# A change to a kernel

A Trainium2 kernel in raw Bass. Each change is traced through the code before it is run; then its result is given, and at the end why.

## The inputs

From the reference program:

~~~python
kernel_name = 'mk_decoder_postln_d1_seqx_r8_e1b203'
~~~

The reference program's inputs, by name, type and shape:

~~~text
x: float32 [1, 1024, 128]
ctx_1024: float32 [1, 6404, 128]
mask_SxS2_ik0: int32 [1024, 6404]
L0_attn_Wq: float32 [128, 128]
L0_attn_bq: float32 [128]
L0_attn_Wk: float32 [128, 8]
L0_attn_bk: float32 [8]
L0_attn_Wv: float32 [128, 8]
L0_attn_bv: float32 [8]
L0_attn_Wo: float32 [128, 128]
L0_attn_bo: float32 [128]
L0_xattn_Wq: float32 [128, 128]
L0_xattn_bq: float32 [128]
L0_xattn_Wk: float32 [128, 128]
L0_xattn_bk: float32 [128]
L0_xattn_Wv: float32 [128, 128]
L0_xattn_bv: float32 [128]
L0_xattn_Wo: float32 [128, 128]
L0_xattn_bo: float32 [128]
L0_ffn_router_w: float32 [8, 128]
L0_ffn_router_b: float32 [8]
L0_ffn_expert_w: float32 [8, 128, 128]
L0_ffn_expert_b: float32 [8, 128]
~~~

## The kernel

This version passes the check below. Parts that the changes do not touch are left out, as marked.

~~~python
from contextlib import ExitStack
from functools import partial
import concourse.bass as bass
from concourse import mybir
F32 = mybir.dt.float32
BF16 = mybir.dt.bfloat16
I32 = mybir.dt.int32
U8 = mybir.dt.uint8
ALU = mybir.AluOpType
ACT = mybir.ActivationFunctionType
AX = mybir.AxisListType
ds = bass.ds
P = 128
D = 128
Q = 1024
QT = Q // P
HEADS = 16
DH = D // HEADS
GH = 2
NG = HEADS // GH
KEYS = 6404
PAIR = 256
NP = -(-KEYS // PAIR)
# ... lines 24 to 27 left out
MIN_PAIRS = 3
SPLIT = 3
SROWS = SPLIT * SPLIT * DH
PEN = SROWS
MAXROW = SROWS + 1
KR = MAXROW + SPLIT
CH = GH * PAIR // P
NBANK = GH * QT * PAIR // 512
E = 8
# ... lines 37 to 39 left out
VW = DH + 1
def decoder_layer(nc, t, out):
    ctx = ExitStack()
    with ctx:
        def sb(name, shape, dt=F32):
            return ctx.enter_context(nc.sbuf_tensor(name, shape, dt))
# ... lines 46 to 52 left out
        xT = sb("xT", [P, Q])
        wq_s, wo_s = sb("wq_s", [P, D]), sb("wo_s", [P, D])
        wq_x, wk_x, wv_x, wo_x = (sb(n, [P, D]) for n in ("wq_x", "wk_x", "wv_x", "wo_x"))
        wk_s, wv_s = sb("wk_s", [P, DH]), sb("wv_s", [P, DH])
        bq_s, bq_x, bk_x = sb("bq_s", [P, 1]), sb("bq_x", [P, 1]), sb("bk_x", [P, 1])
        bk_s = sb("bk_s", [DH, 1])
        bv_s = sb("bv_s", [P, DH])
        bv_x = sb("bv_x", [P, D])
        bo = sb("bo", [P, D])
        ident = sb("ident", [P, P])
        penI = sb("penI", [P, P], BF16)
        ones = sb("ones", [P, P], BF16)
        zrow = sb("zrow", [P, 512], BF16)
        Qs = sb("Qs", [P, HEADS, Q], BF16)
        Kself = sb("Kself", [P, Q], BF16)
        Kx = sb("Kx", [P, 3, GH, KPAD], BF16)
        prob = sb("prob", [P, CH, Q])
        Vs = sb("Vs", [P, Q // P, VW])
        Vx = sb("Vx", [P, NB, HEADS, VW])
        vst = sb("vst", [P, 2, GH, VW])
        real = sb("real", [P, NB])
        ctxs = sb("ctxs", [P, PAIR])
        kf = sb("kf", [P, PAIR])
        kr = sb("kr", [P, PAIR])
        vf = sb("vf", [P, 2, D])
        kp = sb("kp", [P, SPLIT, PAIR], BF16)
        gint = sb("gint", [P, QT, PAIR], I32)
        grow = sb("grow", [P, QT, PAIR], BF16)
        gcol = sb("gcol", [P, QT, PAIR], BF16)
        mx = sb("mx", [P, 2, GH * QT])
        mxt = sb("mxt", [P, GH * QT])
        negm = sb("negm", [GH * QT, P])
        negr = sb("negr", [GH * QT, P])
        mxp = sb("mxp", [GH * QT, SPLIT, P], BF16)
        osb = sb("osb", [P, 512])
        rden = sb("rden", [P, 4, 2 * GH])
        attn = sb("attn", [P, QT, D])
        cnt = sb("cnt", [P, NB])
        lp = sb("lp", [P, 2 * NB], BF16)
        sm = sb("sm", [P, 2, NP])
        down = sb("down", [P, NP])
        steer = sb("steer", [1, 4], I32)
        sc1 = sb("sc1", [P, 8])
        penr = sb("penr", [NB, P], BF16)
        stat = sb("stat", [P, QT, 6])
        mv = sb("mv", [P, QT, 2])
        rstd = sb("rstd", [P, QT])
        eps = sb("eps", [P, 1])
        lg = sb("lg", [P, 6, QT, E])
        rsm = sb("rsm", [P, 4, QT])
# ... lines 103 to 113 stand in the diff
        maskI = [Kx[:, b, :, :].rearrange("p h k -> p (h k)").bitcast(I32) for b in range(2)]
        dead8 = Kx[:, 2, 0, 0:KPAD // 2].bitcast(U8)
        acc8 = Kx[:, 2, 0, KPAD // 2:KPAD].bitcast(U8)
        acc = Kx[:, 2, 1, :]
        we = Kx[:, 0, :, :].rearrange("p h k -> p (h k)")[:, 0:2 * E * D].bitcast(F32) \
            .rearrange("p (e o) -> p e o", e=E)
        qd = dram("qd", [SPLIT, D, Q], BF16)
        ksd = dram("ksd", [SPLIT * DH, Q], BF16)
        kd = dram("kd", [HEADS, SPLIT * DH, KPAD], BF16)
        tail = dram("tail", [1 + SPLIT, KPAD], BF16)
        ST = [ps(f"ST{n}", [P, Q]) for n in range(2)]
        SR_BANK = (0, 1, 2, 0, 1, 2, 0, 1)
        SR_BACK = (2, 2, 4, 3, 3, 3, 3, 3)
        SR = [ps(f"SR{n}", [P, 512]) for n in range(2)]
        O = ps("O", [P, 512])
# ... lines 129 to 144 stand in the diff
        block = ctx.enter_context(nc.Block())
        def kstack(a, g, rows, hh, start, size):
            if a == "s":
                return Kself[0:rows, ds(start, size)]
            return Kx[0:rows, g % 3, hh, ds(start, size)]
        def loop(eng, start, end):
            if isinstance(end, int):
                yield from range(start, end)
            else:
                with eng.Fori(start, end) as i:
                    yield i
        def at(eng, value):
            return value if isinstance(value, int) else eng.snap(value)
        def wait_count(eng, semaphore, value):
            eng.wait_ge(semaphore, value)
            eng.sem_inc(S("passed"), 1)
        def pe_attention(pe, a, n, n1, general):
            rows_r = SROWS if a == "s" else SROWS + 1
            def row_bank(g, U, i, j):
                pe.wait_ge(S(a + "_row_free"), U * NBANK + (j + 3 - SR_BACK[j]))
                hh = j // (NBANK // GH)
                for r in range(2):
                    qt = 2 * (j % (NBANK // GH)) + r
                    o = SR[SR_BANK[j]][:, r * PAIR:(r + 1) * PAIR]
                    mm = nc.tensor.matmul(o, Qs[0:rows_r, GH * g + hh, qt * P:(qt + 1) * P],
                                          kstack(a, g, rows_r, hh, i * PAIR, PAIR),
                                          start=True, stop=not general, skip_group_check=True)
                    if general:
                        mm = nc.tensor.matmul(o, penI[:, :], grow[:, qt, :], start=False, stop=True,
                                              skip_group_check=True)
                mm.then_inc(S(a + "_row_ready"), 1)
# ... lines 176 to 181 left out
            def column(g, T, i, c):
                b, hh = c // GH, c % GH
# ... lines 184 to 186 left out
                for half in range(2):
                    mm = nc.tensor.matmul(ST[c % 2][:, half * 512:(half + 1) * 512],
                                          kstack(a, g, KR, hh, i * PAIR + b * P, P),
                                          Qs[0:KR, GH * g + hh, half * 512:(half + 1) * 512],
                                          start=True, stop=not general, skip_group_check=True)
                    if general:
                        for qt in range(4 * half, 4 * half + 4):
                            mm = nc.tensor.matmul(ST[c % 2][:, qt * P:(qt + 1) * P],
# ... lines 195 to 197 left out
                mm.then_inc(S(a + "_col_ready"), 1)
                if general and c == CH - 1:
                    pe.drain().then_inc(S("gcol_free"), 1)
            def values(T, i, b, back=0):
                pe.wait_ge(S(a + "_exp"), T * CH + (GH * b + GH + 2 - CH * back))
                if a == "x":
                    pe.wait_ge(S("v_staged"), T * 2 + (b + 1 - 2 * back))
                for hh in range(GH):
                    for half in range(2):
                        r = 32 * (2 * hh + half)
                        v = Vs[:, 2 * i + b, :] if a == "s" else vst[:, b, hh, :]
                        mm = nc.tensor.matmul(O[r:r + VW, :], v,
                                              prob[:, GH * b + hh, half * 512:(half + 1) * 512],
                                              start=False, stop=False, skip_group_check=True)
                mm.then_inc(S(a + "_pv"), 1)
            def clear_o(g):
                if g:
                    pe.wait_ge(S(a + "_o_copied"), g)
                nc.tensor.matmul(O[:, :], zrow[:, 0:P], zrow[:, :], start=True, stop=False,
                                 skip_group_check=True)
            def max_turn(g):
                pe.wait_ge(S(a + "_mx"), n1 * (g + 1))
# ... lines 220 to 223 left out
                nc.tensor.transpose(M[0:GH * QT, 0:P], mx[:, g % 2, :], ident[:, :]) \
                    .then_inc(S(a + "_mx_turned"), 1)
            def o_turn(g):
                pe.wait_ge(S(a + "_o_copied"), g + 1)
                pe.wait_ge(S(a + "_mx_copied"), min(g + 2, NG))
                if g:
                    pe.wait_ge(S(a + "_normed"), g)
                for t_ in range(4):
                    mm = nc.tensor.transpose(M[:, t_ * P:(t_ + 1) * P], osb[:, t_ * P:(t_ + 1) * P],
# ... lines 233 to 238 stand in the diff
            row_begin(0)
            for j in range(NBANK):
                row_bank(0, 0, 0, j)
            row_end()
# ... lines 243 to 255 left out
            def step(g, T, i, rg, ri, first=False, last=False):
# ... lines 257 to 266 left out
                if first:
                    rows(1), before(), rows(2)
                    pe.wait_ge(S(f"{a}_max_in{g % 2}"), 16 * SPLIT * (g // 2 + 1))
# ... lines 270 to 300 left out
        def act_attention(act, a, n):
            def step(T):
                for c in range(CH):
                    act.wait_ge(S(a + "_col_ready"), T * CH + (c + 1))
                    if c % GH == 0:
                        act.wait_ge(S(a + "_pv"), T * 2 + (c // GH + 1))
                    nc.scalar.activation(prob[:, c, :], ST[c % 2][:, :], ACT.Exp).then_inc(S(a + "_exp"), 1)
            def copy_o(g):
# ... lines 309 to 311 left out
                nc.scalar.copy(osb[:, :], O[:, :]).then_inc(S(a + "_o_copied"), 1)
# ... lines 313 to 320 left out
        def dve_attention(dve, a, n, n1):
# ... lines 322 to 334 left out
            def split_max(g):
                def chain(ins):
                    parts[0] += 1
                    ins.then_inc(S(a + "_mx_chain"), 1)
                    dve.wait_ge(S(a + "_mx_chain"), parts[0])
                dve.wait_ge(S(a + "_mx_turned"), g + 1)
                if g:
                    dve.wait_ge(S(f"{a}_max_in{(g - 1) % 2}"), 16 * SPLIT * ((g - 1) // 2 + 1))
# ... lines 343 to 351 left out
            def normalise(g):
                dve.wait_ge(S(a + "_o_turned"), g + 1)
                o = M[:, :].rearrange("p (t h f r) -> p t h f r", t=4, h=GH, f=2)
                nc.vector.reciprocal(rden[:, :, :], M[:, :].rearrange("p (t s r) -> p t s r", t=4, s=4)
                                     [:, :, :, DH]).then_inc(S(a + "_rden"), 1)
                dve.wait_ge(S(a + "_rden"), g + 1)
                rd = rden[:, :, :].rearrange("p t (h f) -> p t h f", h=GH)
                for hh in range(GH):
                    for half in range(2):
                        h0 = (GH * g + hh) * DH
                        ins = nc.vector.tensor_tensor(
                            attn[:, 4 * half:4 * half + 4, h0:h0 + DH], o[:, :, hh, half, 0:DH],
                            rd[:, :, hh, half].unsqueeze(2).to_broadcast([P, 4, DH]), ALU.mult)
                ins.then_inc(S(a + "_normed"), 1)
            dve.sem_inc(S(a + "_row_free"), 2)
# ... lines 367 to 374 left out
            for g in range(NG):
                T0 = at(dve, n * g)
                done = at(dve, n1 * (g + 1))
                if g + 1 < NG:
                    row_later(g + 1, at(dve, T0 + n + 1), done + 1)
                if g:
                    normalise(g - 1)
                if g + 1 < NG:
                    for i in loop(dve, 1, n1):
                        row_later(g + 1, at(dve, T0 + n + 1 + i), done + 1 + i)
# ... lines 385 to 391 left out
        def sp_max_rows(sp, a, g):
            sp.wait_ge(S(a + "_mx_parts"), g + 1)
            for k in range(SPLIT):
                sp.dma_start(Qs[MAXROW + k:MAXROW + k + 1, GH * g:GH * (g + 1), :]
                             .rearrange("o h (t f) -> o (h t) f", f=P),
                             mxp[:, k, :]).then_inc(S(f"{a}_max_in{g % 2}"), 16)
        def split3(e, src, rest, parts, chain):
            chain(e.tensor_copy(parts[0], src))
            chain(e.tensor_tensor(rest, src, parts[0], ALU.subtract))
            chain(e.tensor_copy(parts[1], rest))
            chain(e.tensor_tensor(src, rest, parts[1], ALU.subtract))
            chain(e.tensor_copy(parts[2], src))
        def chainer(eng, name):
            n_ = [0]
            def chain(ins):
                n_[0] += 1
                ins.then_inc(S(name), 1)
                eng.wait_ge(S(name), n_[0])
            return chain
        @block.sync
        def _(sp):
# ... lines 413 to 428 stand in the diff
            load(bv_x[:, :], t["bv_x"].rearrange("(o f) -> o f", o=1).to_broadcast([P, D]), "in_w")
            load(wr[:, :], t["wr"], "in_w")
# ... lines 431 to 458 stand in the diff
            p0 = sp.snap(sp.value_load(steer[0:1, 0:1], min_val=0, max_val=NP - MIN_PAIRS))
# ... lines 460 to 476 stand in the diff
                with sp.Fori(0, n) as i:
                    p = sp.snap(nc.s_assert_within(p0 + i, 0, NP - 1))
                    for k in range(SPLIT):
                        sp.dma_start(Kx[k * SPLIT * DH:(k + 1) * SPLIT * DH, g % 3, :, ds(i * PAIR, PAIR)],
                                     kd[GH * g:GH * (g + 1), :, ds(i * PAIR, PAIR)].rearrange("h r k -> r h k")) \
                            .then_inc(S(f"kx_in{g % 3}"), 16)
                    sp.dma_start(Kx[PEN:KR, g % 3, :, ds(i * PAIR, PAIR)],
                                 tail[:, ds(p * PAIR, PAIR)].rearrange("r (o k) -> r o k", o=1)
                                 .to_broadcast([1 + SPLIT, GH, PAIR])) \
                        .then_inc(S(f"kx_in{g % 3}"), 16)
# ... lines 487 to 499 stand in the diff
            sp.wait_ge(S("stored"), 16 * QT)
        @block.gpsimd
        def _(pool):
            g_ = nc.gpsimd
            g_.memset(ident[:, :], 0.0).then_inc(S("cst0"), 1)
            g_.memset(penI[:, :], 0.0).then_inc(S("cst0"), 1)
            g_.memset(real[:, :], 1.0).then_inc(S("cst0"), 1)
            pool.wait_ge(S("cst0"), 3)
            g_.affine_select(out=ident[:, :], in_=ident[:, :], compare_op=ALU.not_equal, fill=1.0, base=0,
                             pattern=[[-1, P]], channel_multiplier=1).then_inc(S("cst"), 1)
            g_.affine_select(out=penI[:, :], in_=penI[:, :], compare_op=ALU.not_equal, fill=PENALTY, base=0,
                             pattern=[[-1, P]], channel_multiplier=1).then_inc(S("cst"), 1)
            g_.affine_select(out=real[:, :], in_=real[:, :], compare_op=ALU.is_ge, fill=0.0, base=-FRONT,
                             pattern=[[P, NB]], channel_multiplier=1).then_inc(S("cst"), 1)
# ... lines 514 to 527 stand in the diff
                pool.wait_ge(S(f"mask_in{q % 2}"), 16 * (q // 2 + 1))
                dst = acc8 if q == 0 else dead8
                for c in range(4):
                    w = slice(c * half, (c + 1) * half)
                    g_.tensor_scalar(dst[:, w], maskI[q % 2][:, w], 0.0, None, ALU.is_equal) \
                        .then_inc(S("mask_used"), 1)
                pool.wait_ge(S("mask_used"), 4 * (q + 1))
                if q:
                    g_.tensor_tensor(acc8.bitcast(I32), acc8.bitcast(I32), dead8.bitcast(I32), ALU.add) \
                        .then_inc(S("mask_added"), 1)
                    pool.wait_ge(S("mask_added"), q)
                if q + 2 < QT:
                    load_mask(q + 2)
            g_.tensor_copy(acc[:, :], acc8).then_inc(S("mask_counts"), 1)
            pool.wait_ge(S("steered"), 1)
# ... lines 543 to 558 stand in the diff
                               .rearrange("p o h d -> p (o h) d")).then_inc(S("v_staged"), 1)
            def gen_fetch(dst, view, U, i):
                wait_count(pool, S(view + "_free"), U + 1)
                pool.dma_start(gint[:, :, :], t["mask"].rearrange("(t p) k -> p t k", p=P)
                               [:, :, ds(i * PAIR, PAIR)]).then_inc(S(view + "_in"), 16)
                wait_count(pool, S(view + "_in"), U * 16 + 16)
                g_.tensor_scalar(dst[:, :, :], gint[:, :, :], 0.0, None, ALU.is_equal) \
                    .then_inc(S(view + "_ready"), 1)
                wait_count(pool, S(view + "_ready"), U + 1)
            def stream(gen):
                if gen:
                    pool.sem_inc(S("grow_free"), 1)
                    pool.sem_inc(S("gcol_free"), 1)
                    with pool.Fori(0, n) as i:
                        gen_fetch(grow, "grow", i, i)
                    gen_fetch(grow, "grow", n, 0)
                def step(g, T, i, gr, ir):
                    if gen:
                        gen_fetch(gcol, "gcol", T, i)
                        if gr < NG:
                            gen_fetch(grow, "grow", pool.snap(T + n + 1), ir)
                    stage_v(g, T, i, 0)
                    stage_v(g, T, i, 1)
                for g in range(NG):
                    T0 = at(pool, n * g)
                    with pool.Fori(0, n1) as i:
                        step(g, pool.snap(T0 + i), i, g + 1, i + 1)
                    step(g, pool.snap(T0 + n1), n1, g + 2, 0)
            wait_count(pool, S("vx_made"), n * 4)
            with pool.If(general == 1):
                stream(True)
# ... lines 590 to 598 stand in the diff
        @block.vector
        def _(dve):
# ... lines 601 to 607 stand in the diff
                dve.wait_ge(S("in_x" if a == "s" else "in_w"), 16 * (7 if a == "s" else 14))
                ch(v.tensor_scalar(qf, ST[0][:, :], bq[:, 0:1], SCALE, ALU.add, ALU.mult))
                n_ = [0]
                def c2(ins):
                    n_[0] += 1
# ... lines 613 to 637 stand in the diff
                                    ALU.subtract, ALU.mult).then_inc(S(a + "_x"), 1)
                dve.wait_ge(S(a + "_xT"), 1)
                v.tensor_copy(xT[:, :], ST[0][:, :]).then_inc(S(a + "_xT_copied"), 1)
            dve.wait_ge(S("counted"), 1)
            ch(v.tensor_copy(cnt[:, :], M[:, 0:NB]))
            ch(v.tensor_scalar(lp[:, 0:NB], cnt[:, :], float(Q), None, ALU.is_lt))
            v.scalar_tensor_tensor(out=lp[:, NB:2 * NB], in0=cnt[:, :], scalar=0.0, in1=lp[:, 0:NB],
                                   op0=ALU.is_gt, op1=ALU.mult).then_inc(S("flags"), 1)
            dve.wait_ge(S("flag_sums"), 1)
# ... lines 647 to 653 stand in the diff
            ch(v.tensor_scalar(sc1[:, 4:5], sc1[:, 1:2], 0.0, None, ALU.is_gt))
            ch(v.tensor_tensor(sc1[:, 5:6], sc1[:, 3:4], sc1[:, 4:5], ALU.max))
            ch(v.tensor_scalar(sc1[:, 6:7], sc1[:, 5:6], float(NP), None, ALU.mult))
            ch(v.tensor_tensor(sc1[:, 6:7], sc1[:, 6:7], sc1[:, 2:3], ALU.max))
            ch(v.tensor_scalar(sc1[:, 6:7], sc1[:, 6:7], float(MIN_PAIRS), None, ALU.max))
            ch(v.tensor_scalar(sc1[:, 7:8], sc1[:, 6:7], -1.0, float(NP), ALU.mult, ALU.add))
            ch(v.tensor_copy(steer[0:1, 0:1], sc1[0:1, 7:8]))
            ch(v.tensor_copy(steer[0:1, 1:2], sc1[0:1, 6:7]))
            ch(v.tensor_scalar(steer[0:1, 3:4], sc1[0:1, 6:7], -1.0, None, ALU.add))
            v.tensor_copy(steer[0:1, 2:3], sc1[0:1, 5:6]).then_inc(S("steered"), 1)
            ch(v.tensor_scalar(sc1[:, 0:1], sc1[:, 5:6], -PENALTY, PENALTY, ALU.mult, ALU.add))
            v.tensor_scalar(penr[:, :], M[0:NB, 192:192 + P], float(Q), sc1[0:NB, 0:1], ALU.is_equal,
                            ALU.mult).then_inc(S("pen_made"), 1)
            dve.wait_ge(S("pen_made"), 1)
            n = dve.snap(dve.value_load(steer[0:1, 1:2], min_val=MIN_PAIRS, max_val=NP))
            n1 = dve.snap(dve.value_load(steer[0:1, 3:4], min_val=MIN_PAIRS - 1, max_val=NP - 1))
# ... lines 670 to 676 stand in the diff
                    blk = dve.snap(nc.s_assert_within((p0 + i) * 2 + b, 0, NB - 1))
                    dst = Vx[:, ds(i * 2 + b, 1), :, :].rearrange("p o h d -> p (o h) d")
                    v.tensor_tensor(vf[:, b, :], ST[1][:, b * D:(b + 1) * D], bv_x[:, :], ALU.add) \
                        .then_inc(S("vf_made"), 1)
                    dve.wait_ge(S("vf_made"), i * 2 + (b + 1))
                    v.tensor_scalar(dst[:, :, 0:DH], vf[:, b, :].rearrange("p (h d) -> p h d", d=DH),
# ... lines 683 to 691 stand in the diff
            L = M[:, 0:QT * E].rearrange("p (t e) -> p t e", e=E)
            def bc(a):
                return a.unsqueeze(2).to_broadcast([P, QT, E])
            ch(v.tensor_tensor(lg[:, 0], L, br[:, :].unsqueeze(1).to_broadcast([P, QT, E]), ALU.add))
            ch(v.tensor_reduce(rsm[:, 0, :], lg[:, 0], AX.X, ALU.max))
            ch(v.tensor_tensor(lg[:, 1], lg[:, 0], bc(rsm[:, 0, :]), ALU.subtract))
            v.tensor_tensor(lg[:, 3], lg[:, 0], bc(rsm[:, 0, :]), ALU.is_equal).then_inc(S("shifted"), 1)
            dve.wait_ge(S("shifted"), 1)
            ch(v.tensor_tensor(lg[:, 3], lg[:, 3], down[:, NP - E:NP].unsqueeze(1).to_broadcast([P, QT, E]), ALU.mult))
            ch(v.tensor_reduce(rsm[:, 1, :], lg[:, 3], AX.X, ALU.max))
            ch(v.tensor_tensor(lg[:, 4], lg[:, 3], bc(rsm[:, 1, :]), ALU.is_equal))
            dve.wait_ge(S("router_exp"), 1)
# ... lines 704 to 723 stand in the diff
                                ALU.subtract, ALU.mult).then_inc(S("out_done"), 1)
        @block.scalar
# ... lines 726 to 733 stand in the diff
            std("s")
            act.wait_ge(S("steered"), 1)
            n = act.snap(act.value_load(steer[0:1, 1:2], min_val=MIN_PAIRS, max_val=NP))
            act.preload_act_table(ACT.Exp)
            act.sem_inc(S("x_exp"), 2)
            act_attention(act, "x", n)
# ... lines 740 to 768 stand in the diff
            pe.sem_inc(S("s_pv"), 2)
            pe_attention(pe, "s", SELF_PAIRS, SELF_PAIRS - 1, False)
            pe.wait_ge(S("s_normed"), NG)
            pe.wait_ge(S("mask_counts"), 1)
            for j in range(NB):
                mm = mmul(M[:, j:j + 1], acc[:, j * P:(j + 1) * P], ones[:, 0:1], start=True, stop=True)
            mm.then_inc(S("counted"), 1)
            pe.wait_ge(S("flags"), 1)
            mmul(M[:, 64:64 + 2 * NB], ones[:, :], lp[:, :], start=True, stop=True)
            nc.tensor.transpose(M[0:NB, 192:192 + P], cnt[:, :], ident[:, :]).then_inc(S("flag_sums"), 1)
            pe.wait_ge(S("steered"), 1)
# ... lines 780 to 785 stand in the diff
                mmul(ST[0][:, 0:PAIR], wk_x[:, :], ctxs[:, :], start=True, stop=True).then_inc(S("x_k_ready"), 1)
                for b in range(2):
                    mm = mmul(ST[1][:, b * D:(b + 1) * D], ctxs[:, b * P:(b + 1) * P], wv_x[:, :],
                              start=True, stop=True)
                mm.then_inc(S("x_v_ready"), 1)
            def project_out(a, w):
# ... lines 792 to 794 left out
                for q in range(QT):
                    mm = nc.tensor.transpose(ST[0][:, q * P:(q + 1) * P], attn[:, q, :], ident[:, :])
                mm.then_inc(S(a + "_aT"), 1)
                pe.wait_ge(S(a + "_aT_copied"), 1)
                for q in range(QT):
                    mm = mmul(ST[1][:, q * D:(q + 1) * D], aT[:, q * P:(q + 1) * P], w[:, :], start=True, stop=True)
                    if q % 4 == 3:
                        mm.then_inc(S(a + "_y"), 1)
                pe.wait_ge(S(a + "_x"), QT)
                for q in range(QT):
                    mm = nc.tensor.transpose(ST[0][:, q * P:(q + 1) * P], x[:, q, :], ident[:, :])
                mm.then_inc(S(a + "_xT"), 1)
# ... lines 807 to 813 stand in the diff
                pe_attention(pe, "x", n, n1, True)
            with pe.Else():
                pe_attention(pe, "x", n, n1, False)
            project_out("x", wo_x)
# ... lines 818 to 837 stand in the diff
    from concourse.bass_utils import run_bass_kernel_spmd
    a = {k: np.asarray(v) for k, v in inputs.items()}
    x, c = a["x"][0], a["ctx_1024"][0]
    front = lambda m: np.concatenate([np.zeros((m.shape[0], FRONT), m.dtype), m], 1)
    laid = {
        "x": x, "xT": x.T, "ctxT": front(c.T), "mask": front(a["mask_SxS2_ik0"]),
        "wq_s": a["L0_attn_Wq"], "wk_s": a["L0_attn_Wk"], "wv_s": a["L0_attn_Wv"], "wo_s": a["L0_attn_Wo"],
        "bq_s": a["L0_attn_bq"], "bk_s": a["L0_attn_bk"], "bv_s": a["L0_attn_bv"], "bo_s": a["L0_attn_bo"],
        "wq_x": a["L0_xattn_Wq"].T, "wk_x": a["L0_xattn_Wk"].T, "wv_x": a["L0_xattn_Wv"].T,
        "wo_x": a["L0_xattn_Wo"].T,
        "bq_x": a["L0_xattn_bq"], "bk_x": a["L0_xattn_bk"], "bv_x": a["L0_xattn_bv"], "bo_x": a["L0_xattn_bo"],
        "wr": a["L0_ffn_router_w"].T, "br": a["L0_ffn_router_b"],
        "we": a["L0_ffn_expert_w"].transpose(2, 0, 1).reshape(D, E * D), "be": a["L0_ffn_expert_b"],
        "countdown": np.arange(NP, 0, -1).astype(np.float32),
# ... lines 852 to 858 left out
    out = nc.dram_tensor("out_0", (Q, D), F32, kind="ExternalOutput").ap()
    decoder_layer(nc, t, out)
    r = run_bass_kernel_spmd(nc, [arrays], core_ids=[0])
    return r.results[0]["out_0"].reshape(1, Q, D)
~~~

## The check

Each version is built for the chip and then run in the instruction-level simulator with its race detector on. The run must end, and the outputs must be finite and agree with the reference within bounds. A version can fail by a data race, a semaphore race, a deadlock, NaN or inf, wrong values, a read of memory that it has not written, or a refusal by the build. The simulator fills memory that was never written with NaN and refuses most reads of bytes that still belong to an earlier tile. The race detector takes semaphore waits and drains, with what follows from them, as order. Queue order serves between TensorE's matmuls and transposes, except in the row-tile case below; on another engine it does not order a compute instruction's write after an earlier compute instruction's read, whatever the distance. It also counts as data races, when nothing orders them, two engines on one PSUM bank and 32-partition quadrant, reads included; two matmuls from different row tiles of one tiling mode into one bank and quadrant; and two Pool instructions in which different Q7 cores both read or both write the same 16 partitions, the cores being counted from each operand's start partition. A wait on an engine's compute instruction covers its earlier compute instructions. Most reads of SBUF or PSUM bytes last written under another tensor's name are refused, padding included.

## Change 1, to the kernel above

~~~diff
--- before.py
+++ after.py
@@ -103,11 +103,10 @@
         wr = sb("wr", [P, E])
         br = sb("br", [P, E])
         be = sb("be", [E, D])
-        coefT = sb("coefT", [E, P])
         qf, qr = prob[:, 0, :], prob[:, 1, :]
         qp = prob[:, 2:4, :].bitcast(BF16)[:, :, :].rearrange("p a q -> p (a q)")[:, 0:SPLIT * Q] \
             .rearrange("p (a q) -> p a q", a=SPLIT)
-        aT = prob[:, 0, :]
+        aT, coefT = prob[:, 0, :], prob[0:E, 1, :]
         kp8 = [m_[0:DH, h * 4:h * 4 + 4, :].rearrange("p a b -> p (a b)") for m_, h in ((grow, 0), (grow, 1), (gcol, 0))]
         kf8 = gint[0:DH, 0:4, :].rearrange("p a b -> p (a b)").bitcast(F32)
         kr8 = gint[0:DH, 4:8, :].rearrange("p a b -> p (a b)").bitcast(F32)
@@ -129,16 +128,16 @@
         M = ps("M", [P, 512])
         SR.append(M)
         sems = {n_: sem(n_) for n_ in (
-            "in_x in_w cst0 cst q_out k_out k_in krow s_k_ready s_k_ev s_k_parts s_v_ready vs_ones vs_made "
+            "in_x in_r bo_added in_w cst0 cst q_out k_out k_in krow s_k_ready s_k_ev s_k_parts s_v_ready vs_ones vs_made "
             "mask_in0 mask_in1 mask_used mask_added mask_counts counted flags flag_sums steered pen_made "
             "ctx_in x_k_ready x_k_ev x_k_parts kd_out x_v_ready vf_made vx_made kx_in0 kx_in1 kx_in2 "
             "v_staged grow_in grow_ready grow_free gcol_in gcol_ready gcol_free dve_chain "
-            "passed bo2 logits shifted router_exp coef coefT coefT_copied y_all y_bias f_res f_var f_std "
+            "passed we_in logits shifted router_exp coef coefT coefT_copied y_all y_bias f_sum f_res f_stats f_var f_std "
             "out_done stored").split()}
         for a_ in "sx":
-            for n_ in ("q_ready q_parts q_in row_ready row_free mx mx_turned mx_copied mx_chain mx_parts "
+            for n_ in ("q_ready q_parts q_in0 q_in row_ready row_free mx mx_turned mx_copied mx_chain mx_parts "
                        "max_in0 max_in1 col_ready exp pv o_copied o_turned rden normed aT aT_copied y res "
-                       "var std x xT xT_copied").split():
+                       "stats var std x xT xT_copied").split():
                 sems[f"{a_}_{n_}"] = sem(f"{a_}_{n_}")
         def S(name):
             return sems[name]
@@ -233,6 +232,8 @@
                                              ident[:, :])
                 mm.then_inc(S(a + "_o_turned"), 1)
             def loaded(g):
+                if g == 1:
+                    pe.wait_ge(S(a + "_q_in"), 16 * 9)
                 if a == "x":
                     pe.wait_ge(S(f"kx_in{g % 3}"), n * (4 * 16 * (g // 3 + 1)))
             loaded(0)
@@ -413,16 +414,36 @@
             def load(dst, src, name):
                 sp.dma_start(dst, src).then_inc(S(name), 16)
             load(xT[:, :], t["xT"], "in_x")
-            load(wq_s[:, :], t["wq_s"], "in_x")
-            load(wk_s[:, :], t["wk_s"], "in_x")
-            load(wv_s[:, :], t["wv_s"], "in_x")
-            load(bq_s[:, :], t["bq_s"].rearrange("(p o) -> p o", o=1), "in_x")
-            load(bk_s[:, :], t["bk_s"].rearrange("(p o) -> p o", o=1), "in_x")
-            load(bv_s[:, :], t["bv_s"].rearrange("(o f) -> o f", o=1).to_broadcast([P, DH]), "in_x")
-            load(x[:, :, :], t["x"].rearrange("(t p) d -> p t d", p=P), "in_w")
-            load(wo_s[:, :], t["wo_s"], "in_w")
-            load(bo[:, :], t["bo_s"].rearrange("(o f) -> o f", o=1).to_broadcast([P, D]), "in_w")
-            for n_, b_ in (("wq_x", wq_x), ("wk_x", wk_x), ("wv_x", wv_x), ("wo_x", wo_x)):
+            load(x[:, :, :], t["x"].rearrange("(t p) d -> p t d", p=P), "in_r")
+            load(bo[:, :], t["bo_s"].rearrange("(o f) -> o f", o=1).to_broadcast([P, D]), "in_r")
+            sp.wait_ge(S("cst"), 7)
+            load(Qs[PEN:PEN + 1, :, :].rearrange("o h q -> o (h q)"), ones[:, :], "krow")
+            for h in range(2):
+                load(Kself[PEN:PEN + 1, h * 512:(h + 1) * 512], zrow[0:1, :], "krow")
+            def stack_q(a, beside=None):
+                base = {"s": 0, "x": 1}[a]
+                for k in range(SPLIT):
+                    sp.wait_ge(S(a + "_q_parts"), 2 * k + 1)
+                    load(qd[k], qp[:, k, :], "q_out")
+                if beside:
+                    beside()
+                sp.wait_ge(S("q_out"), 48 * (base + 1))
+                for name, h0, h1 in (("_q_in0", 0, GH), ("_q_in", GH, HEADS)):
+                    for k in range(SPLIT):
+                        for b in range(SPLIT):
+                            r = (k * SPLIT + b) * DH
+                            load(Qs[r:r + DH, h0:h1, :],
+                                 qd[k].rearrange("(h d) q -> d h q", d=DH)[:, h0:h1, :], a + name)
+                    if name == "_q_in0" and a == "s":
+                        sp.wait_ge(S("k_out"), 48)
+                        for k in range(SPLIT):
+                            load(Kself[k * SPLIT * DH:(k + 1) * SPLIT * DH, :], ksd[:, :], "k_in")
+            def k_out():
+                sp.wait_ge(S("s_k_parts"), 5)
+                for b in range(SPLIT):
+                    load(ksd[b * DH:(b + 1) * DH, :], kp8[b], "k_out")
+            stack_q("s", k_out)
+            for n_, b_ in (("wo_s", wo_s), ("wq_x", wq_x), ("wk_x", wk_x), ("wv_x", wv_x), ("wo_x", wo_x)):
                 load(b_[:, :], t[n_], "in_w")
             load(bq_x[:, :], t["bq_x"].rearrange("(p o) -> p o", o=1), "in_w")
             load(bk_x[:, :], t["bk_x"].rearrange("(p o) -> p o", o=1), "in_w")
@@ -431,28 +452,10 @@
             load(br[:, :], t["br"].rearrange("(o f) -> o f", o=1).to_broadcast([P, E]), "in_w")
             load(be[:, :], t["be"], "in_w")
             load(down[:, :], t["countdown"].rearrange("(o f) -> o f", o=1).to_broadcast([P, NP]), "in_w")
-            sp.wait_ge(S("cst"), 8)
-            for h in range(2):
-                load(Kself[PEN:PEN + 1, h * 512:(h + 1) * 512], zrow[0:1, :], "krow")
             for k in range(SPLIT):
                 load(tail[1 + k, :].rearrange("(a b) -> a b", a=NB), ones[0:NB, :], "krow")
-            def stack_q(a):
-                base = {"s": 0, "x": 1}[a]
-                for k in range(SPLIT):
-                    sp.wait_ge(S(a + "_q_parts"), 2 * k + 1)
-                    load(qd[k], qp[:, k, :], "q_out")
-                sp.wait_ge(S("q_out"), 48 * (base + 1))
-                for k in range(SPLIT):
-                    for b in range(SPLIT):
-                        r = (k * SPLIT + b) * DH
-                        load(Qs[r:r + DH, :, :], qd[k].rearrange("(h d) q -> d h q", d=DH), a + "_q_in")
-            sp.wait_ge(S("s_k_parts"), 5)
-            for b in range(SPLIT):
-                load(ksd[b * DH:(b + 1) * DH, :], kp8[b], "k_out")
-            stack_q("s")
-            sp.wait_ge(S("k_out"), 48)
-            for k in range(SPLIT):
-                load(Kself[k * SPLIT * DH:(k + 1) * SPLIT * DH, :], ksd[:, :], "k_in")
+            sp.wait_ge(S("bo_added"), 1)
+            load(bo[:, :], t["bo_x"].rearrange("(o f) -> o f", o=1).to_broadcast([P, D]), "in_w")
             for g in range(NG):
                 sp_max_rows(sp, "s", g)
             sp.wait_ge(S("steered"), 1)
@@ -460,17 +463,21 @@
             n = sp.snap(sp.value_load(steer[0:1, 1:2], min_val=MIN_PAIRS, max_val=NP))
             sp.wait_ge(S("pen_made"), 1)
             load(tail[0, :].rearrange("(a b) -> a b", a=NB), penr[:, :], "krow")
-            with sp.Fori(0, n) as i:
-                p = sp.snap(nc.s_assert_within(p0 + i, 0, NP - 1))
-                wait_count(sp, S("x_v_ready"), i)
-                sp.dma_start(ctxs[:, :], t["ctxT"][:, ds(p * PAIR, PAIR)]).then_inc(S("ctx_in"), 16)
-                wait_count(sp, S("x_k_parts"), (i + 1) * 5)
+            n1 = sp.snap(sp.value_load(steer[0:1, 3:4], min_val=MIN_PAIRS - 1, max_val=NP - 1))
+            def k_parts_out(i):
+                wait_count(sp, S("x_k_parts"), i * 5 + 5)
                 for b in range(SPLIT):
                     sp.dma_start(kd[:, b * DH:(b + 1) * DH, ds(i * PAIR, PAIR)], kp[:, b, :]) \
                         .then_inc(S("kd_out"), 16)
-                wait_count(sp, S("kd_out"), (i + 1) * 48)
-            stack_q("x")
-            sp.wait_ge(S("krow"), 16 * (2 + SPLIT + 1))
+            sp.dma_start(ctxs[:, :], t["ctxT"][:, ds(p0 * PAIR, PAIR)]).then_inc(S("ctx_in"), 16)
+            with sp.Fori(0, n1) as i:
+                p = sp.snap(nc.s_assert_within(p0 + i + 1, 0, NP - 1))
+                wait_count(sp, S("x_v_ready"), i + 1)
+                sp.dma_start(ctxs[:, :], t["ctxT"][:, ds(p * PAIR, PAIR)]).then_inc(S("ctx_in"), 16)
+                k_parts_out(i)
+            k_parts_out(n1)
+            wait_count(sp, S("kd_out"), n * 48)
+            sp.wait_ge(S("krow"), 16 * (3 + SPLIT + 1))
             def load_k(g):
                 if g >= 3:
                     wait_count(sp, S("x_pv"), n * (2 * (g - 2)) + 2)
@@ -487,13 +494,13 @@
             sp.wait_ge(S("counted"), 1)
             for g in range(3):
                 load_k(g)
+            stack_q("x")
             for g in range(NG):
                 sp_max_rows(sp, "x", g)
                 if g >= 1 and g + 2 < NG:
                     load_k(g + 2)
             sp.wait_ge(S("x_normed"), NG)
-            load(bo[:, :], t["bo_x"].rearrange("(o f) -> o f", o=1).to_broadcast([P, D]), "bo2")
-            load(we, t["we"].rearrange("d (e o) -> d e o", e=E), "bo2")
+            load(we, t["we"].rearrange("d (e o) -> d e o", e=E), "we_in")
             for q in range(QT):
                 sp.wait_ge(S("out_done"), q + 1)
                 load(out.rearrange("(t p) d -> p t d", p=P)[:, q, :], attn[:, q, :], "stored")
@@ -514,14 +521,13 @@
             g_.memset(ones[:, :], 1.0).then_inc(S("cst"), 1)
             g_.memset(zrow[:, :], 0.0).then_inc(S("cst"), 1)
             g_.memset(eps[:, :], EPS).then_inc(S("cst"), 1)
-            pool.wait_ge(S("s_k_ev"), 1)
-            ch = chainer(pool, "s_k_parts")
-            split3(g_, kf8, kr8, [kp8[b] for b in range(SPLIT)], ch)
             half = KPAD // 4
             def load_mask(q):
                 if q >= 2:
                     pool.wait_ge(S("mask_used"), 4 * (q - 1))
                 pool.dma_start(maskI[q % 2], t["mask"][q * P:(q + 1) * P, :]).then_inc(S(f"mask_in{q % 2}"), 16)
+            pool.wait_ge(S("s_q_in"), 16 * 9)
+            pool.wait_ge(S("k_in"), 48)
             load_mask(0)
             load_mask(1)
             for q in range(QT):
@@ -543,16 +549,6 @@
             n = pool.snap(pool.value_load(steer[0:1, 1:2], min_val=MIN_PAIRS, max_val=NP))
             n1 = pool.snap(pool.value_load(steer[0:1, 3:4], min_val=MIN_PAIRS - 1, max_val=NP - 1))
             general = pool.snap(pool.value_load(steer[0:1, 2:3], min_val=0, max_val=1))
-            with pool.Fori(0, n) as i:
-                wait_count(pool, S("x_k_ev"), i + 1)
-                wait_count(pool, S("kd_out"), i * 48)
-                c5 = pool.snap(i * 5)
-                k = [0]
-                def ch(ins):
-                    k[0] += 1
-                    ins.then_inc(S("x_k_parts"), 1)
-                    wait_count(pool, S("x_k_parts"), c5 + k[0])
-                split3(g_, kf[:, :], kr[:, :], [kp[:, b, :] for b in range(SPLIT)], ch)
             def stage_v(g, T, i, b):
                 wait_count(pool, S("x_pv"), T * 2 + (b + 1))
                 g_.tensor_copy(vst[:, b, :, :], Vx[:, ds(i * 2 + b, 1), GH * g:GH * (g + 1), :]
@@ -590,9 +586,11 @@
             with pool.Else():
                 stream(False)
         def layer_norm(dve, a, chain):
+            dve.wait_ge(S(a + "_res"), QT)
             for q in range(QT):
-                dve.wait_ge(S(a + "_res"), q + 1)
-                chain(nc.vector.bn_stats(stat[:, q, :], x[:, q, :]))
+                nc.vector.bn_stats(stat[:, q, :], x[:, q, :]).then_inc(S(a + "_stats"), 1)
+            for q in range(QT):
+                dve.wait_ge(S(a + "_stats"), q + 1)
                 nc.vector.bn_aggr(mv[:, q, :], stat[:, q, :]).then_inc(S(a + "_var"), 1)
             dve.wait_ge(S(a + "_std"), 1)
             chain(nc.vector.reciprocal(rstd[:, :], rstd[:, :]))
@@ -601,7 +599,6 @@
             v = nc.vector
             ch = chainer(dve, "dve_chain")
             v.memset(Kself[64:96, :], 1.0).then_inc(S("cst"), 1)
-            v.memset(Qs[64:96, :, :], 1.0).then_inc(S("cst"), 1)
             v.memset(Vs[:, :, :], 1.0).then_inc(S("vs_ones"), 1)
             def scaled_q(a, bq):
                 dve.wait_ge(S(a + "_q_ready"), 1)
@@ -613,25 +610,30 @@
                     ins.then_inc(S(a + "_q_parts"), 1)
                     dve.wait_ge(S(a + "_q_parts"), n_[0])
                 split3(v, qf, qr, [qp[:, b, :] for b in range(SPLIT)], c2)
+            scaled_q("s", bq_s)
             dve.wait_ge(S("s_k_ready"), 1)
             v.tensor_scalar(kf8, ST[1][0:DH, :], bk_s[:, 0:1], None, ALU.add).then_inc(S("s_k_ev"), 1)
-            scaled_q("s", bq_s)
+            dve.wait_ge(S("s_k_ev"), 1)
+            split3(v, kf8, kr8, [kp8[b] for b in range(SPLIT)], chainer(dve, "s_k_parts"))
             dve.wait_ge(S("s_v_ready"), 1)
             dve.wait_ge(S("vs_ones"), 1)
             v.tensor_tensor(Vs[:, :, 0:DH], M[:, 0:QT * DH].rearrange("p (b d) -> p b d", d=DH),
                             bv_s[:, :].unsqueeze(1).to_broadcast([P, QT, DH]), ALU.add) \
                 .then_inc(S("vs_made"), 1)
+            dve.wait_ge(S("in_r"), 32)
+            add_bo = lambda: v.tensor_tensor(x[:, :, :], x[:, :, :], bo[:, :].unsqueeze(1)
+                                             .to_broadcast([P, QT, D]), ALU.add)
+            add_bo().then_inc(S("bo_added"), 1)
+            dve.wait_ge(S("bo_added"), 1)
             dve_attention(dve, "s", SELF_PAIRS, SELF_PAIRS - 1)
             def project_out(a):
                 dve.wait_ge(S(a + "_aT"), 1)
                 v.tensor_copy(aT, ST[0][:, :]).then_inc(S(a + "_aT_copied"), 1)
-                dve.wait_ge(S("in_w"), 16 * 14)
-                if a == "x":
-                    dve.wait_ge(S("bo2"), 32)
-                for q in range(QT):
-                    dve.wait_ge(S(a + "_y"), q // 4 + 1)
-                    ch(v.tensor_tensor(x[:, q, :], x[:, q, :], ST[1][:, q * D:(q + 1) * D], ALU.add))
-                    v.tensor_tensor(x[:, q, :], x[:, q, :], bo[:, :], ALU.add).then_inc(S(a + "_res"), 1)
+                for h in range(2):
+                    dve.wait_ge(S(a + "_y"), h + 1)
+                    w = slice(4 * h, 4 * h + 4)
+                    v.tensor_tensor(x[:, w, :], x[:, w, :], ST[1][:, h * 512:(h + 1) * 512]
+                                    .rearrange("p (t d) -> p t d", d=D), ALU.add).then_inc(S(a + "_res"), 4)
                 layer_norm(dve, a, ch)
                 for q in range(QT):
                     v.tensor_scalar(x[:, q, :], x[:, q, :], mv[:, q, 0:1], rstd[:, q:q + 1],
@@ -647,7 +649,7 @@
             ch(v.tensor_reduce(sm[:, 0, :], M[:, 64:64 + NB].rearrange("p (k b) -> p k b", b=2), AX.X, ALU.max))
             ch(v.tensor_reduce(sc1[:, 1:2], M[:, 64 + NB:64 + 2 * NB], AX.X, ALU.max))
             ch(v.tensor_scalar(sm[:, 0, :], sm[:, 0, :], 0.0, None, ALU.is_gt))
-            dve.wait_ge(S("in_w"), 16 * 14)
+            dve.wait_ge(S("in_w"), 16 * 13)
             ch(v.tensor_tensor(sm[:, 1, :], sm[:, 0, :], down[:, :], ALU.mult))
             ch(v.tensor_reduce(sc1[:, 2:3], sm[:, 1, :], AX.X, ALU.max))
             ch(v.tensor_scalar(sc1[:, 3:4], sc1[:, 2:3], 0.0, None, ALU.is_equal))
@@ -670,7 +672,6 @@
             p0 = dve.snap(dve.value_load(steer[0:1, 0:1], min_val=0, max_val=NP - MIN_PAIRS))
             with dve.Fori(0, n) as i:
                 dve.wait_ge(S("x_k_ready"), i + 1)
-                dve.wait_ge(S("x_k_parts"), i * 5)
                 v.tensor_scalar(kf[:, :], ST[0][:, 0:PAIR], bk_x[:, 0:1], None, ALU.add).then_inc(S("x_k_ev"), 1)
                 dve.wait_ge(S("x_v_ready"), i + 1)
                 for b in range(2):
@@ -683,9 +684,20 @@
                                     real[:, ds(blk, 1)], None, ALU.mult).then_inc(S("vx_made"), 1)
                     v.tensor_copy(dst[:, :, DH:DH + 1], real[:, ds(blk, 1)].unsqueeze(1)
                                   .to_broadcast([P, HEADS, 1])).then_inc(S("vx_made"), 1)
+                c5 = dve.snap(i * 5)
+                k_ = [0]
+                def part(ins):
+                    k_[0] += 1
+                    ins.then_inc(S("x_k_parts"), 1)
+                    wait_count(dve, S("x_k_parts"), c5 + k_[0])
+                wait_count(dve, S("x_k_ev"), i + 1)
+                wait_count(dve, S("kd_out"), i * 48)
+                split3(v, kf[:, :], kr[:, :], [kp[:, b, :] for b in range(SPLIT)], part)
                 dve.wait_ge(S("vx_made"), i * 4 + 4)
             project_out("s")
             scaled_q("x", bq_x)
+            dve.wait_ge(S("in_w"), 16 * 13)
+            ch(add_bo())
             dve_attention(dve, "x", n, n1)
             project_out("x")
             dve.wait_ge(S("logits"), 1)
@@ -704,20 +716,27 @@
             ch(v.tensor_reduce(rsm[:, 2, :], lg[:, 2], AX.X, ALU.add))
             ch(v.reciprocal(rsm[:, 3, :], rsm[:, 2, :]))
             v.tensor_tensor(lg[:, 5], lg[:, 4], bc(rsm[:, 3, :]), ALU.mult).then_inc(S("coef"), 1)
-            dve.wait_ge(S("coef"), 1)
-            for q in range(QT):
-                dve.wait_ge(S("coefT"), q + 1)
-                v.tensor_copy(coefT[:, :], M[0:E, 128:128 + P]).then_inc(S("coefT_copied"), 1)
-                dve.wait_ge(S("y_all"), q + 1)
-                dve.wait_ge(S("y_bias"), q + 1)
-                ch(v.tensor_tensor(x[:, q, :], x[:, q, :], M[:, 256:256 + D], ALU.add))
-                for e in range(E):
-                    ins = v.scalar_tensor_tensor(out=x[:, q, :], in0=ST[q % 2][:, e * D:(e + 1) * D],
-                                                 scalar=lg[:, 5, q, e:e + 1], in1=x[:, q, :],
-                                                 op0=ALU.mult, op1=ALU.add)
-                    if e + 1 < E:
-                        ch(ins)
-                ins.then_inc(S("f_res"), 1)
+            for h in range(2):
+                dve.wait_ge(S("y_bias"), h + 1)
+                w = slice(4 * h, 4 * h + 4)
+                ch(v.tensor_tensor(x[:, w, :], x[:, w, :], (M if h else O)[:, :]
+                                   .rearrange("p (t d) -> p t d", d=D), ALU.add))
+            done = 0
+            for u in range(0, 2 * QT, 2):
+                dve.wait_ge(S("y_all"), u + 2)
+                for e in range(E // 2):
+                    for r in range(2):
+                        q = 2 * (u // 4) + r
+                        if done >= 2 and not (e == 0 and u % 4 == 0):
+                            dve.wait_ge(S("f_sum"), done - 1)
+                        col = 4 * ((u // 2) % 2) + e
+                        v.scalar_tensor_tensor(
+                            out=x[:, q, :], in0=ST[(u // 2) % 2][:, r * 512 + e * D:r * 512 + (e + 1) * D],
+                            scalar=lg[:, 5, q, col:col + 1], in1=x[:, q, :],
+                            op0=ALU.mult, op1=ALU.add).then_inc(S("f_sum"), 1)
+                        done += 1
+            dve.wait_ge(S("f_sum"), done)
+            dve.sem_inc(S("f_res"), QT)
             layer_norm(dve, "f", ch)
             for q in range(QT):
                 v.tensor_scalar(attn[:, q, :], x[:, q, :], mv[:, q, 0:1], rstd[:, q:q + 1],
@@ -726,8 +745,15 @@
         def _(act):
             def std(a):
                 act.wait_ge(S(a + "_var"), QT)
-                act.wait_ge(S("cst"), 8)
+                act.wait_ge(S("cst"), 7)
                 nc.scalar.activation(rstd[:, :], mv[:, :, 1], ACT.Sqrt, bias=eps[:, 0:1]).then_inc(S(a + "_std"), 1)
+            act.dma_start(wq_s[:, :], t["wq_s"]).then_inc(S("in_x"), 16)
+            act.dma_start(wk_s[:, :], t["wk_s"]).then_inc(S("in_x"), 16)
+            act.dma_start(wv_s[:, :], t["wv_s"]).then_inc(S("in_x"), 16)
+            act.dma_start(bq_s[:, :], t["bq_s"].rearrange("(p o) -> p o", o=1)).then_inc(S("in_x"), 16)
+            act.dma_start(bk_s[:, :], t["bk_s"].rearrange("(p o) -> p o", o=1)).then_inc(S("in_x"), 16)
+            act.dma_start(bv_s[:, :], t["bv_s"].rearrange("(o f) -> o f", o=1).to_broadcast([P, DH])) \
+                .then_inc(S("in_x"), 16)
             act.preload_act_table(ACT.Exp)
             act.sem_inc(S("s_exp"), 2)
             act_attention(act, "s", SELF_PAIRS)
@@ -740,29 +766,31 @@
             std("x")
             act.wait_ge(S("shifted"), 1)
             nc.scalar.activation(lg[:, 2], lg[:, 1], ACT.Exp).then_inc(S("router_exp"), 1)
+            act.wait_ge(S("coefT"), 1)
+            for h in range(2):
+                nc.scalar.copy(coefT[:, h * 512:(h + 1) * 512], SR[h][0:E, :]).then_inc(S("coefT_copied"), 1)
             std("f")
         @block.tensor
         def _(pe):
             mmul = nc.tensor.matmul
             pe.wait_ge(S("in_x"), 16 * 7)
-            for h in range(2):
-                mm = mmul(ST[1][0:DH, h * 512:(h + 1) * 512], wk_s[:, :], xT[:, h * 512:(h + 1) * 512],
-                          start=True, stop=True)
-            mm.then_inc(S("s_k_ready"), 1)
             def project_q(a, w):
                 for h in range(2):
                     mm = mmul(ST[0][:, h * 512:(h + 1) * 512], w[:, :], xT[:, h * 512:(h + 1) * 512],
                               start=True, stop=True)
                 mm.then_inc(S(a + "_q_ready"), 1)
             project_q("s", wq_s)
+            for h in range(2):
+                mm = mmul(ST[1][0:DH, h * 512:(h + 1) * 512], wk_s[:, :], xT[:, h * 512:(h + 1) * 512],
+                          start=True, stop=True)
+            mm.then_inc(S("s_k_ready"), 1)
             for b in range(Q // P):
                 mm = mmul(M[:, b * DH:(b + 1) * DH], xT[:, b * P:(b + 1) * P], wv_s[:, :], start=True, stop=True)
             mm.then_inc(S("s_v_ready"), 1)
-            pe.wait_ge(S("cst"), 8)
-            pe.wait_ge(S("in_w"), 16 * 14)
+            pe.wait_ge(S("cst"), 7)
             pe.wait_ge(S("vs_made"), 1)
-            pe.wait_ge(S("krow"), 16 * (2 + SPLIT))
-            pe.wait_ge(S("s_q_in"), 16 * 9)
+            pe.wait_ge(S("krow"), 16 * 3)
+            pe.wait_ge(S("s_q_in0"), 16 * 9)
             pe.wait_ge(S("k_in"), 16 * 3)
             pe.wait_ge(S("s_k_ev"), 1)
             pe.wait_ge(S("s_q_parts"), 5)
@@ -780,6 +808,7 @@
             n = pe.snap(pe.value_load(steer[0:1, 1:2], min_val=MIN_PAIRS, max_val=NP))
             n1 = pe.snap(pe.value_load(steer[0:1, 3:4], min_val=MIN_PAIRS - 1, max_val=NP - 1))
             general = pe.snap(pe.value_load(steer[0:1, 2:3], min_val=0, max_val=1))
+            pe.wait_ge(S("in_w"), 16 * 13)
             with pe.Fori(0, n) as i:
                 pe.wait_ge(S("ctx_in"), i * 16 + 16)
                 pe.wait_ge(S("vx_made"), i * 4)
@@ -807,7 +836,7 @@
                 pe.wait_ge(S(a + "_xT_copied"), 1)
             project_out("s", wo_s)
             project_q("x", wq_x)
-            pe.wait_ge(S("x_q_in"), 16 * 9)
+            pe.wait_ge(S("x_q_in0"), 16 * 9)
             pe.wait_ge(S("x_q_parts"), 5)
             pe.sem_inc(S("x_pv"), 2)
             with pe.If(general == 1):
@@ -818,20 +847,26 @@
             for q in range(QT):
                 mm = mmul(M[:, q * E:(q + 1) * E], xT[:, q * P:(q + 1) * P], wr[:, :], start=True, stop=True)
             mm.then_inc(S("logits"), 1)
-            pe.wait_ge(S("bo2"), 32)
-            for q in range(QT):
-                if q >= 2:
-                    pe.wait_ge(S("f_res"), q - 1)
-                for h in range(2):
-                    mm = mmul(ST[q % 2][:, h * 512:(h + 1) * 512], xT[:, q * P:(q + 1) * P],
-                              we[:, 4 * h:4 * h + 4, :].rearrange("p e o -> p (e o)"), start=True, stop=True)
-                mm.then_inc(S("y_all"), 1)
-                pe.wait_ge(S("coef"), 1)
-                if q:
-                    pe.wait_ge(S("f_res"), q)
-                nc.tensor.transpose(M[0:E, 128:128 + P], lg[:, 5, q, :], ident[:, :]).then_inc(S("coefT"), 1)
-                pe.wait_ge(S("coefT_copied"), q + 1)
-                mmul(M[:, 256:256 + D], coefT[:, :], be[:, :], start=True, stop=True).then_inc(S("y_bias"), 1)
+            pe.wait_ge(S("we_in"), 16)
+            for u in range(2 * QT):
+                if u >= 4:
+                    pe.wait_ge(S("f_sum"), 8 * (u // 2 - 1))
+                q, h = 2 * (u // 4) + u % 2, (u // 2) % 2
+                mmul(ST[h][:, (u % 2) * 512:(u % 2 + 1) * 512], xT[:, q * P:(q + 1) * P],
+                     we[:, 4 * h:4 * h + 4, :].rearrange("p e o -> p (e o)"), start=True, stop=True) \
+                    .then_inc(S("y_all"), 1)
+                if u == 3:
+                    pe.wait_ge(S("coef"), 1)
+                    for q in range(QT):
+                        mm = nc.tensor.transpose(SR[q // 4][0:E, (q % 4) * P:(q % 4 + 1) * P], lg[:, 5, q, :],
+                                                 ident[:, :])
+                    mm.then_inc(S("coefT"), 1)
+                    pe.wait_ge(S("coefT_copied"), 2)
+                    for q in range(QT):
+                        o = (M if q >= 4 else O)[:, (q % 4) * D:(q % 4 + 1) * D]
+                        mm = mmul(o, coefT[:, q * P:(q + 1) * P], be[:, :], start=True, stop=True)
+                        if q % 4 == 3:
+                            mm.then_inc(S("y_bias"), 1)
 def kernel(**inputs):
     import numpy as np
     import concourse.bacc as bacc
~~~

### Trace

1. The hunks, in order.
 - Tiles: `coefT` becomes `prob[0:E, 1, :]`.
 - Semaphores: `in_r`, `bo_added`, `we_in`, `f_sum`, `f_stats`, `q_in0` and `stats` are added, and `bo2` goes.
 - `loaded(1)` waits for `q_in`.
 - SP start: input loads are split over SP and ACT, `Qs` row PEN is filled by DMA, and `stack_q` is split in two. The `in_w` loads come later, then the `tail` loads, and then `bo_x`.
 - SP cross phase: `ctxs` is prefetched, and `stack_q("x")` moves after `load_k`.
 - Pool: both key splits leave, and the mask loads get two waits.
 - DVE: `layer_norm`, the key splits, the `bo` adds and the expert sum change.
 - ACT: six loads and the `coefT` copy are added.
 - PE: projection order, thresholds and the expert loop change.

2. `cst` threshold, 8 to 7. Pool prints three `affine_select` and three memsets (`ones`, `zrow`, `eps`), and DVE keeps `Kself[64:96]`. That is seven, and 7 needs every one. SP, ACT and PE all wait for 7. Closed.

3. `Qs` row 72. Does every byte the matmuls read still have a writer? SROWS is 3*3*8 = 72, PEN 72, MAXROW 73, KR 76. Rows 0 to 71 come from `stack_q`, and rows 73 to 75 from `sp_max_rows`. Row 72 comes from `load(Qs[PEN:PEN+1...], ones[:, :], "krow")`: 16*1024 = 16384 elements against 128*128 = 16384. The source is ordered by `cst` 7. Self row scores read rows 0 to 71 only, and column scores read 0 to 75. The bytes have writers, but whether PE waits for row 72 rests on `krow`.

4. `krow` increments, all from SP, 16 each:
 - (a) one for `Qs` row 72,
 - (b) two for the halves of `Kself` row 72,
 - (c) three for `tail[1 + k]`,
 - (d) one for `tail[0]` after `pen_made`.

 The last wait, `16 * (3 + SPLIT + 1)` = 112, needs all seven. The PE wait is now `pe.wait_ge(S("krow"), 16 * 3)` = 48. Before, it was 80, all five increments then possible, since (d) needs `pen_made`, which lies after the self attention that PE runs past its wait.
 Can (c) be in flight while PE waits for 48? Between (b) and (c) SP passes waits for `s_q_parts` 1, 3, 5, `s_k_parts` 5, `q_out` 48 and `k_out` 48. None is on `krow`. None depends on PE having passed the 48 wait: `s_q_parts` and `s_k_parts` come from DVE after PE's projections, which precede that wait. SP then issues `in_w` and (c) with no further wait.

5. Could something else order (a) and (b) complete before (c) starts? The waits name other DMAs' semaphores. The Trainium skill's DMA page says completion is not FIFO per issuing engine, and that two in-flight DMAs sharing a semaphore can fill each other's count. The `Qs` load has a one-row destination, so its engine spread may differ from the others', and the sequencer may post part of the 16 at once for k under 16. So 48 can be reached by, say, both of (b) plus one of (c), with (a) still out. The wait can be met by different increments, and (a)'s write of `Qs` row 72 against PE's column read is then not ordered by it. Does PE have another wait covering (a)? `s_k_ev`, `s_q_parts` and `vs_made` do not. This is a semaphore race.

6. `in_w`: five weights, `bq_x`, `bk_x`, `bv_x`, `wr`, `br`, `be`, `down` make 12, and `bo_x` makes 13. All three waits are for 13. `in_x`: one on SP and six on ACT, 7. `in_r`: two, 32. Each wait needs the full set. `bo_x` overwrites `bo` only after `bo_added`. Closed.

7. `stack_q`: `q_in0` and `q_in` take nine DMAs each, waited as 144. The second set is on its own semaphore, so the split does not repeat step 4's pattern. `q_out` for "x" starts only after DVE's cross query, well after the 48 wait. PE reads groups 1 and up after `loaded(1)`. Closed.

8. Cross key loop. First trip: SP loads `ctxs` for `p0`; PE waits for `ctx_in` 16; DVE writes `kf`, waits for `kd_out` 0 and splits to `x_k_parts` 5. SP waits for `x_v_ready` 1, reloads `ctxs`, then stores `kp`. Trip i: DVE waits for `kd_out` 48i before overwriting `kp`; SP issues set i only after 5i+5. Last: `k_parts_out(n1)`, then `kd_out` 48n. PE's next write of `ST[0]` follows `vx_made` 4i, and that increment comes after the `kf` read on DVE. No cycle, no early reuse.

9. Removed Pool splits: DVE now does `split3` on `kf8`, with `s_k_ev` waited first and its own `s_k_parts` chain; SP waits for 5. Order on DVE, queries then keys, matches SP's waits. Pool's `s_q_in` and `k_in` waits need nothing that Pool does after them. No deadlock.

10. Layer norm: two `res` increments of 4 give QT; `bn_aggr` q waits for `stats` q+1. The second `add_bo` follows `x_xT`-style ordering: DVE waits for `s_xT` before it touches `x` again. Closed.

11. Expert part. `coefT` is written by ACT from `SR` 0 and 1 after `coefT`; PE waits for `coefT_copied` 2. `y_bias` 1 covers bank `O`, `y_bias` 2 covers `M`; DVE reads `O` while PE writes `M`, different banks. DVE's read of `lg[:, 5]` without a `coef` wait is covered: PE waited for `coef` before `y_bias`. At u = 4, PE waits for `f_sum` 8: eight adds consumed u = 0 and 1 in `ST[0]`. At u = 6 it waits for 16, freeing `ST[1]`; at u = 14, 48. In the adds, item `done` waits for `done - 1`, so the same `x[:, q]` two items back is finished; the exempt pair starts new tiles. The total is 64. Closed.

12. Weighing. Counts, values and progress elsewhere hold. The one fault is `krow`: PE's threshold of 48 shares its semaphore with three `tail` loads that nothing orders after that wait, early in the run. The race needs no unlucky slot assignment, because the possible overlap follows from program order alone. The unordered read of `Qs` or `Kself` row 72 is its data-side consequence and would be second. The forecast is a semaphore race at PE's `krow` wait, unless the detector credits SP queue order to DMAs.

Verdict before the run: it fails with a semaphore race (chance of passing: 17 in 100).

### Result

The version deadlocked.

~~~text
DeadlockException: Deadlock detected!
simulate(): machine quiescent with 11 timeline(s) still parked — deadlock:
  The program has branches, so an instruction said to be still to come may never run.
  Core 0: DVE is stuck at I-3542 (TensorScalarPtr, kernel.py:606): in_w (Sem103) is 208 and must be >= 224. Everything found on this core that adds to it has run; SP I-108 (DMACopy, kernel.py:415) is the last in program order.
  Core 0: ACT is stuck at I-5379 (EventSemaphore, just before kernel.py:308): x_col_ready (Sem205) is 0 and must be >= 1. PE I-7911 (Matmult, kernel.py:193) would add 1, but comes 153 instructions after I-7683, where PE is stuck; 191 more instructions would add to it.
  Core 0: PL is stuck at I-1994 (EventSemaphore, just before kernel.py:554): x_pv (Sem207) is 0 and must be >= 1. PE I-7683 (EventSemaphore, just after kernel.py:779) would add 2, but PE is stuck at it; 96 more instructions would add to it.
  Core 0: PE is stuck at I-7683 (EventSemaphore, just after kernel.py:779): x_q_in0 (Sem194) is 0 and must be
~~~

## Trying a fix

DVE is parked at `TensorScalarPtr`, the first operation of `scaled_q("x", bq_x)`: `in_w` is 208 and must be at least 224. The `in_w` loads now number thirteen: five weights, `bq_x`, `bk_x`, `bv_x`, `wr`, `br`, `be`, `down` and `bo_x`, so 16 * 13 = 208. The change moved `x` and the self `bo` to `in_r` and `bo_x` onto `in_w`, but the wait in `scaled_q` kept 14; step 6 overlooked it. No `x_q_parts` follow, so SP cannot load the queries. The PE line, cut after "must be", names `x_q_in0`; ACT and Pool wait on PE. The wait must ask for 13. Separately, step 5's `krow` slip stands: the `tail` loads need to follow the increments that PE's 48 counts, which an SP wait supplies without making PE wait for them.

~~~diff
--- before.py
+++ after.py
@@ -453,4 +453,5 @@
             load(be[:, :], t["be"], "in_w")
             load(down[:, :], t["countdown"].rearrange("(o f) -> o f", o=1).to_broadcast([P, NP]), "in_w")
+            sp.wait_ge(S("krow"), 16 * 3)
             for k in range(SPLIT):
                 load(tail[1 + k, :].rearrange("(a b) -> a b", a=NB), ones[0:NB, :], "krow")
@@ -603,5 +604,5 @@
             def scaled_q(a, bq):
                 dve.wait_ge(S(a + "_q_ready"), 1)
-                dve.wait_ge(S("in_x" if a == "s" else "in_w"), 16 * (7 if a == "s" else 14))
+                dve.wait_ge(S("in_x" if a == "s" else "in_w"), 16 * (7 if a == "s" else 13))
                 ch(v.tensor_scalar(qf, ST[0][:, :], bq[:, 0:1], SCALE, ALU.add, ALU.mult))
                 n_ = [0]
~~~

All thirteen `in_w` increments complete without the cross queries, so 208 releases DVE, then SP's `stack_q("x")` and PE. The new SP wait counts three loads already issued after `cst`, so it cannot close a cycle, and it orders the `tail` increments after those that PE counted. The main risk is a fault hidden behind the deadlock, in the cross attention, the second `bo` add or the expert sum, none of which has run yet; their printed counts appear to close. Chance of passing: 77 in 100.

The patched version passed the check.

The run confirms that 208 releases the cross queries and that nothing behind them fails; a chip run was not made. The new `krow` wait was not tested alone. "step 5's `krow` slip stands" is false: the failing run went past PE's wait for 48 with no race reported, and SP's earlier `q_out` wait already puts the `tail` loads after the three loads that PE counts. The edit that cures is the change from 14 to 13. The patch gives up issuing the `tail` loads without waiting on `krow`.

## Why change 1 failed

A wait for at least a count can pass only if the increments that can come before it reach that count. This follows from how a semaphore wait works. Before the change, fourteen loads stood on `in_w` and every wait on it asked for fourteen, so the unedited wait in `scaled_q` was exact. Changing it to 13 asks for exactly the loads that are issued. Without that edit a chip would hang too, since no instruction supplies the missing increment; not run there.

The trace in hindsight. Step 6 went wrong: "All three waits are for 13." Its count of 13 loads was right, but only the edited waits were compared with it. A fourth `in_w` wait stands in `scaled_q`, with 14; it is printed in the kernel and falls between two hunks of the diff. Step 7 looked at the "x" query without that wait, and step 12's "Counts, values and progress elsewhere hold" falls with it.

The forecast rested on PE's `krow` wait. Step 4 found no wait on `krow` before the `tail` loads, but step 5 dismissed the others as naming "other DMAs' semaphores". The Trainium skill's DMA page says that a DMA's increment lands only after every earlier write from its engine. The three `qd` loads have 128 rows, so each uses all 16 engines, and SP issues them after the first three `krow` loads. The full `q_out` count of 48 then implies that those three have landed before the `tail` loads start. By that rule step 5's "So 48 can be reached by, say, both of (b) plus one of (c), with (a) still out" and "This is a semaphore race" are false, and so is step 12's "The one fault is `krow`". The `krow` wait in the patched version is spare.

To carry over. When a change moves loads off or onto a counted semaphore, recount its increments and compare the total with every wait on that name, including waits in unchanged lines and those that choose the name or count by a conditional.
